# A change to a kernel

A Trainium2 kernel in Tile for eight cores. Each change is traced through the code before it is run; then its result is given, and at the end why.

## The inputs

From the reference program:

~~~python
kernel_name = 'mk_xattn_ffn_d1_seqx_r8_015368'
~~~

The reference program's inputs, by name, type and shape, before any split over the cores:

~~~text
x: bfloat16 [16, 256, 128]
ctx_768: bfloat16 [16, 64, 96]
L0_xattn_Wq: bfloat16 [128, 512]
L0_xattn_Wk: bfloat16 [96, 512]
L0_xattn_Wv: bfloat16 [96, 512]
L0_xattn_Wout: bfloat16 [512, 128]
L0_xattn_bout: bfloat16 [128]
L0_ffn_W_router: bfloat16 [128, 8]
L0_ffn_W_gate: bfloat16 [8, 128, 256]
L0_ffn_b_gate: bfloat16 [8, 256]
L0_ffn_W_up: bfloat16 [8, 128, 256]
L0_ffn_b_up: bfloat16 [8, 256]
L0_ffn_W_out: bfloat16 [8, 256, 128]
L0_ffn_b_out: bfloat16 [8, 128]
~~~

## The kernel

This version passes the check below.

~~~python
import concourse.bass as bass
import concourse.tile as tile
from concourse import mybir
F32 = mybir.dt.float32
F16 = mybir.dt.float16
BF16 = mybir.dt.bfloat16
ACT = mybir.ActivationFunctionType
ALU = mybir.AluOpType
AX = mybir.AxisListType
CORES = ("core_a", "core_b", "hbm")
NB = 2
NT = 4
D = 128
E = 8
def input_shard_spec():
    return {"x": (CORES, None, None), "ctx_768": (CORES, None, None)}
def kernel(tc, ins, outs):
    nc = tc.nc
    out = outs[0]
    x, ctx = ins["x"], ins["ctx_768"]
    with (
        tc.tile_pool(name="const", bufs=1) as cp,
        tc.tile_pool(name="work", bufs=1) as wp,
        tc.tile_pool(name="ps", bufs=8, space=bass.MemoryType.PSUM) as pp,
        nc.allow_low_precision("fp16 softmax weights"),
    ):
        def bank(dt=F32):
            return pp.tile([128, 512 if dt == F32 else 1024], dt, tag="bank", name="bank")
        ctx_s = cp.tile([128, 96], BF16, name="ctx_s")
        nc.sync.dma_start(out=ctx_s[:], in_=ctx[:, :, :].rearrange("b k c -> (b k) c"))
        wk_s = cp.tile([96, 512], BF16, name="wk_s")
        nc.scalar.dma_start(out=wk_s[:], in_=ins["L0_xattn_Wk"][:, :])
        x_s = cp.tile([128, NT, D], BF16, name="x_s")
        nc.sync.dma_start(out=x_s[:].rearrange("p (b t) d -> p b t d", b=2),
                          in_=x[:, :, :].rearrange("b (p t) d -> p b t d", t=2))
        wq_s = cp.tile([128, 512], BF16, name="wq_s")
        nc.scalar.dma_start(out=wq_s[:], in_=ins["L0_xattn_Wq"][:, :])
        wv_s = cp.tile([96, 512], BF16, name="wv_s")
        nc.sync.dma_start(out=wv_s[:], in_=ins["L0_xattn_Wv"][:, :])
        wo_s = cp.tile([128, 4, D], BF16, name="wo_s")
        nc.sync.dma_start(out=wo_s[:], in_=ins["L0_xattn_Wout"][:, :].rearrange("(c p) d -> p c d", p=128))
        raw, row0, wgt = {}, {}, {}
        for nm_, key in (("g", "gate"), ("u", "up")):
            w_ = ins[f"L0_ffn_W_{key}"]
            raw[nm_] = cp.tile([128, E, 256], BF16, name="raw" + nm_)
            row0[nm_] = cp.tile([128, E, 256], BF16, name="row0" + nm_)
            wgt[nm_] = cp.tile([128, E, 256], BF16, name="w" + nm_)
            nc.sync.dma_start(out=row0[nm_][:], in_=w_[:, 0, :].partition_broadcast(128))
            nc.sync.dma_start(out=raw[nm_][:], in_=w_[:, :, :].rearrange("e d m -> d e m"))
            if nm_ == "g":
                bo_s = cp.tile([128, D], BF16, name="bo_s")
                nc.sync.dma_start(out=bo_s[:], in_=ins["L0_xattn_bout"][:].partition_broadcast(128))
                wr_s = cp.tile([128, E], BF16, name="wr_s")
                nc.sync.dma_start(out=wr_s[:], in_=ins["L0_ffn_W_router"][:, :])
                wr0_s = cp.tile([128, E], BF16, name="wr0_s")
                nc.sync.dma_start(out=wr0_s[:], in_=ins["L0_ffn_W_router"][0, :].partition_broadcast(128))
        w2_s = cp.tile([128, E, 2, D], BF16, name="w2_s")
        nc.sync.dma_start(out=w2_s[:], in_=ins["L0_ffn_W_out"][:, :, :].rearrange("e (c p) d -> p e c d", p=128))
        b2_s = cp.tile([E, D], BF16, name="b2_s")
        nc.sync.dma_start(out=b2_s[:], in_=ins["L0_ffn_b_out"][:, :])
        idb = cp.tile([128, 128], BF16, name="idb")
        nc.vector.memset(idb[:], 1.0)
        nc.gpsimd.affine_select(out=idb[:], in_=idb[:], compare_op=ALU.is_equal, fill=0.0, base=0,
                                pattern=[[-1, 128]], channel_multiplier=1)
        mhalf = cp.tile([128, NT], F32, name="mhalf")
        nc.vector.memset(mhalf[:], -0.5)
        hsel = cp.tile([128, 32], F16, name="hsel")
        nc.vector.memset(hsel[:], 0.0)
        nc.vector.memset(hsel[0:64, 0:31:10], 1.0)
        nc.vector.memset(hsel[64:128, 1:32:10], 1.0)
        xn2 = cp.tile([128, NT, D], F32, name="xn2")
        nc.vector.memset(xn2[:, :, 0:1], 1.0)
        idh = cp.tile([128, 128], F16, name="idh")
        nc.vector.tensor_copy(idh[:], idb[:])
        idf = cp.tile([128, 128], F32, name="idf")
        nc.vector.tensor_copy(idf[:], idb[:])
        wo_h = cp.tile([128, 4, D], F16, name="wo_h")
        nc.gpsimd.tensor_copy(wo_h[:], wo_s[:])
        wr_f = cp.tile([128, E], F32, name="wr_f")
        nc.gpsimd.tensor_sub(wr_f[:], wr_s[:], wr0_s[:])
        mv = cp.tile([128, NT, 2], F32, name="mv")
        st1 = cp.tile([128, NT, 6], F32, name="st1")
        rs = cp.tile([128, NT], F32, name="rs")
        for i in range(NT):
            nc.vector.bn_stats(st1[:, i, :], x_s[:, i, :])
            nc.vector.bn_aggr(mv[:, i, :], st1[:, i, :])
        ve = cp.tile([128, NT], F32, name="ve")
        for b in range(NB):
            q = slice(2 * b, 2 * b + 2)
            nc.gpsimd.tensor_scalar(ve[:, q], mv[:, q, 1], 1e-5, None, ALU.add)
            nc.gpsimd.tensor_tensor(rs[:, q], ve[:, q], mhalf[:, 0:2], ALU.pow)
        pt = bank(BF16)
        nc.tensor.transpose(pt[0:96, 0:128], ctx_s[:], idb[:])
        ctxT = cp.tile([96, 128], BF16, name="ctxT")
        nc.vector.tensor_copy(ctxT[:], pt[0:96, 0:128])
        kT = cp.tile([128, 4, 128], F16, name="kT")
        for half in range(2):
            pk = bank()
            for cc in range(2):
                c = 2 * half + cc
                nc.tensor.matmul(pk[:, cc * 128:(cc + 1) * 128], wk_s[:, c * 128:(c + 1) * 128], ctxT[:])
            eng = nc.vector.tensor_copy if half == 0 else nc.scalar.copy
            eng(kT[:, 2 * half:2 * half + 2, :].rearrange("p c n -> p (c n)"), pk[:, 0:256])
        wqT = cp.tile([128, 4, 128], F16, name="wqT")
        for half in range(2):
            pq = bank(BF16)
            for cc in range(2):
                c = 2 * half + cc
                nc.tensor.transpose(pq[:, cc * 128:(cc + 1) * 128], wq_s[:, c * 128:(c + 1) * 128], idb[:])
            eng = nc.vector.tensor_copy if half == 0 else nc.scalar.copy
            eng(wqT[:, 2 * half:2 * half + 2, :].rearrange("p c n -> p (c n)"), pq[:, 0:256])
        g_s = cp.tile([128, NB, 8, 64], F16, name="g_s")
        pgs = [bank(), bank()]
        for c in range(4):
            for j in range(2):
                nc.tensor.matmul(pgs[j][:, c * 128:(c + 1) * 128], wqT[64 * j:64 * j + 64, c, :],
                                 kT[64 * j:64 * j + 64, c, :])
        for j in range(2):
            o = g_s[:].rearrange("p b (c j) k -> p c j b k", j=2)[:, :, j, :, :]
            i_ = pgs[j][:].rearrange("p (c b k) -> p c b k", c=4, b=2)
            if j == 0:
                nc.scalar.activation(o, i_, ACT.Copy, scale=0.125)
            else:
                nc.vector.tensor_scalar(o, i_, 0.125, None, ALU.mult)
        xn = cp.tile([128, NT, D], F16, name="xn")
        xnT = cp.tile([128, NT, 128], F16, name="xnT")
        for b in range(NB):
            px = bank(F16)
            for t in range(2):
                i = 2 * b + t
                nc.vector.tensor_scalar(xn[:, i, :], x_s[:, i, :], mv[:, i, 0:1], rs[:, i:i + 1],
                                        ALU.subtract, ALU.mult)
                nc.tensor.transpose(px[:, t * 128:(t + 1) * 128], xn[:, i, :], idh[:])
            nc.scalar.copy(xnT[:, 2 * b:2 * b + 2, :].rearrange("p t n -> p (t n)"), px[:, 0:256])
        x1h = cp.tile([128, NT, D], F16, name="x1h")
        for nm_, key in (("g", "gate"), ("u", "up")):
            for e in range(E):
                nc.gpsimd.tensor_sub(wgt[nm_][:, e, :], raw[nm_][:, e, :], row0[nm_][:, e, :])
            nc.sync.dma_start(out=wgt[nm_][0:1, :, :], in_=ins[f"L0_ffn_b_{key}"][:, :].unsqueeze(0))
        nm, pT, rh, pTn = {}, {}, {}, {}
        vw = cp.tile([128, NB, 4, D], F16, name="vw")
        xn2T = cp.tile([128, NT, 128], BF16, name="xn2T")
        xf = cp.tile([128, NT, 128], F32, name="xf")
        mv2 = cp.tile([128, NT, 2], F32, name="mv2")
        st2 = cp.tile([128, NT, 6], F32, name="st2")
        rs2 = cp.tile([128, NT], F32, name="rs2")
        ve2 = cp.tile([128, NT], F32, name="ve2")
        def s_max(i):
            b = i // 2
            s = bank()
            nc.tensor.matmul(s[:], xnT[:, i, :], g_s[:, b, :, :].rearrange("p h k -> p (h k)"))
            nm[i] = cp.tile([128, 8], BF16, name=f"nm{i}")
            nc.vector.tensor_reduce(nm[i][:], s[:].rearrange("p (h k) -> p h k", h=8), AX.X, ALU.max, negate=True)
        vT = cp.tile([128, 4, 128], F16, name="vT")
        def values():
            pv = bank()
            for c in range(4):
                nc.tensor.matmul(pv[:, c * 128:(c + 1) * 128], wv_s[:, c * 128:(c + 1) * 128], ctxT[:])
            nc.scalar.copy(vT[:].rearrange("p c n -> p (c n)"), pv[:])
        def values2(b):
            pw = bank()
            for c in range(4):
                for j in range(2):
                    nc.tensor.matmul(pw[64 * j:64 * j + 64, c * 128:(c + 1) * 128],
                                     vT[64 * j:64 * j + 64, c, b * 64:(b + 1) * 64], wo_h[64 * j:64 * j + 64, c, :])
            nc.scalar.copy(vw[:, b, :, :].rearrange("p c d -> p (c d)"), pw[:])
        def st_exp(i):
            b = i // 2
            st = bank()
            for c in range(4):
                o = st[:, c * 128:(c + 1) * 128]
                nc.tensor.matmul(o, g_s[:, b, 2 * c:2 * c + 2, :].rearrange("p h k -> p (h k)"), xnT[:, i, :],
                                 start=(c == 0), stop=False)
            for c in range(4):
                o = st[:, c * 128:(c + 1) * 128]
                for j in range(2):
                    nc.tensor.matmul(o[64 * j:64 * j + 64, :], nm[i][:, 2 * c + j:2 * c + j + 1].to_broadcast([128, 64]),
                                     idb[:], start=False, stop=(c == 3))
            pT[i] = cp.tile([128, 4, 128], F16, name=f"pT{i}")
            nc.scalar.activation(pT[i][:].rearrange("p c n -> p (c n)"), st[:], ACT.Exp)
        def sums(i):
            psm = bank()
            for c in range(4):
                nc.tensor.matmul(psm[:, 0:8], pT[i][:, c, :], hsel[:, c * 8:(c + 1) * 8], start=(c == 0), stop=(c == 3))
            rh[i] = cp.tile([128, 8], F16, name=f"rh{i}")
            nc.vector.reciprocal(rh[i][:], psm[:, 0:8])
        def norm(i):
            rb = bank()
            for c in range(4):
                for j in range(2):
                    nc.tensor.matmul(rb[64 * j:64 * j + 64, c * 128:(c + 1) * 128],
                                     rh[i][:, 2 * c + j:2 * c + j + 1].to_broadcast([128, 64]), idh[:])
            pTn[i] = cp.tile([128, 4, 128], F16, name=f"pTn{i}")
            nc.vector.tensor_tensor(pTn[i][:].rearrange("p c n -> p (c n)"),
                                    pT[i][:].rearrange("p c n -> p (c n)"), rb[:], ALU.mult)
        yb = {}
        nmr = cp.tile([128, NT], F32, name="nmr")
        def av(i):
            b = i // 2
            yb[i] = y = bank()
            y = y[:, 0:128]
            nc.tensor.matmul(y, idb[:], x_s[:, i, :], start=True, stop=False)
            nc.tensor.matmul(y, idb[:], bo_s[:], start=False, stop=False)
            for c in range(4):
                nc.tensor.matmul(y, pTn[i][:, c, :], vw[:, b, c, :], start=False, stop=(c == 3))
            nc.vector.bn_stats(st2[:, i, :], y)
            nc.vector.bn_aggr(mv2[:, i, :], st2[:, i, :])
            nc.gpsimd.tensor_scalar(ve2[:, i:i + 1], mv2[:, i, 1:2], 1e-5, None, ALU.add)
            nc.gpsimd.tensor_tensor(rs2[:, i:i + 1], ve2[:, i:i + 1], mhalf[:, 0:1], ALU.pow)
            nc.vector.scalar_tensor_tensor(nmr[:, i:i + 1], mv2[:, i, 0:1], -1.0, rs2[:, i:i + 1], ALU.mult, ALU.mult)
        def ln2(i):
            y = yb[i]
            nc.scalar.activation(xn2[:, i, 1:128], y[:, 1:128], ACT.Identity, scale=rs2[:, i:i + 1],
                                 bias=nmr[:, i:i + 1])
            p2 = bank()
            nc.tensor.transpose(p2[:, 0:128], xn2[:, i, :], idf[:])
            nc.scalar.copy(x1h[:, i, :], y[:, 0:128])
            nc.scalar.copy(xf[:, i, :], p2[:, 0:128])
            nc.vector.tensor_copy(xn2T[:, i, :], xf[:, i, :])
        stages = [s_max, st_exp, sums, norm, av, ln2]
        for step in range(len(stages) + NT - 1):
            if step == 1:
                values()
            if step == 2:
                values2(0)
                values2(1)
            for i in range(NT):
                k = step - i
                if 0 <= k < len(stages):
                    stages[k](i)
        pl = bank()
        for i in range(NT):
            nc.tensor.matmul(pl[:, i * 8:(i + 1) * 8], xf[:, i, :], wr_f[:])
        lg = cp.tile([128, NT, E], F32, name="lg")
        nc.vector.tensor_copy(lg[:].rearrange("p t e -> p (t e)"), pl[:, 0:NT * E])
        srt = cp.tile([128, NT, 8], F32, name="srt")
        for i in range(NT):
            nc.vector.max(srt[:, i, :], lg[:, i, :])
        dl = cp.tile([128, NT, E], F32, name="dl")
        nc.vector.tensor_tensor(dl[:], lg[:], srt[:, :, 0:1].to_broadcast([128, NT, E]), ALU.subtract)
        ex = cp.tile([128, NT, E], F32, name="ex")
        last_exp = nc.scalar.activation(ex[:], dl[:], ACT.Exp).ins
        mk = cp.tile([128, NT, E], F32, name="mk")
        nc.vector.tensor_tensor(mk[:], lg[:], srt[:, :, 1:2].to_broadcast([128, NT, E]), ALU.is_ge)
        ws = cp.tile([128, NT, E], F32, name="ws")
        nc.vector.tensor_tensor(ws[:], mk[:], ex[:], ALU.mult)
        z = cp.tile([128, NT], F32, name="z")
        nc.vector.tensor_reduce(z[:], ex[:], AX.X, ALU.add)
        z2 = cp.tile([128, NT], F32, name="z2")
        nc.vector.tensor_reduce(z2[:], ws[:], AX.X, ALU.add)
        zz = cp.tile([128, NT], F32, name="zz")
        nc.vector.scalar_tensor_tensor(zz[:], z[:], 1e-8, z2[:], ALU.mult, ALU.add)
        rz = cp.tile([128, NT], F32, name="rz")
        nc.vector.reciprocal(rz[:], zz[:])
        wh = cp.tile([128, NT, E], F16, name="wh")
        nc.vector.tensor_tensor(wh[:], ws[:], rz[:].unsqueeze(2).to_broadcast([128, NT, E]), ALU.mult)
        pwt = bank(F16)
        for i in range(NT):
            nc.tensor.transpose(pwt[0:8, i * 128:(i + 1) * 128], wh[:, i, :], idh[:])
        weT = cp.tile([8, 512], BF16, name="weT")
        nc.scalar.copy(weT[:], pwt[0:8, 0:512])
        xall = xn2T[:].rearrange("p t n -> p (t n)")
        yf = bank()
        nc.tensor.matmul(yf[:], idh[:], x1h[:].rearrange("p t d -> p (t d)"), start=True, stop=False)
        wbd = cp.tile([128, E, 512], BF16, name="wbd")
        for e in range(1, E):
            nc.sync.dma_start(out=wbd[:, e, :], in_=weT[e:e + 1, :].unsqueeze(1).to_broadcast([1, 128, 512]))
        sg, xw, h = {}, {}, {}
        def gate(e):
            sg[e] = cp.tile([128, 2, 512], BF16, name=f"sg{e}")
            for c in range(2):
                pg = bank()
                nc.tensor.matmul(pg[:], wgt["g"][:, e, c * 128:(c + 1) * 128], xall)
                a = nc.scalar.activation(sg[e][:, c, :], pg[:], ACT.Silu).ins
                if e == 0:
                    tc.add_manual_dep(a, last_exp.name, mybir.DependencyInfo(
                        mybir.DependencyClass.NoSync, mybir.DependencyReason.DATA), reason="one table switch")
        def scaled(e):
            xw[e] = cp.tile([128, 512], BF16, name=f"xw{e}")
            if e == 0:
                wb = bank()
                for i in range(NT):
                    nc.tensor.matmul(wb[:, i * 128:(i + 1) * 128], wh[:, i, e:e + 1].to_broadcast([128, 128]), idh[:])
                nc.vector.tensor_tensor(xw[e][:], xall, wb[:], ALU.mult)
            else:
                nc.vector.tensor_tensor(xw[e][:], xall, wbd[:, e, :], ALU.mult)
        def up(e):
            h[e] = cp.tile([128, 2, 512], BF16, name=f"h{e}")
            for c in range(2):
                pu = bank()
                nc.tensor.matmul(pu[:], wgt["u"][:, e, c * 128:(c + 1) * 128], xw[e][:])
                nc.vector.tensor_tensor(h[e][:, c, :], pu[:], sg[e][:, c, :], ALU.mult)
        def down(e):
            for i in range(NT):
                o = yf[:, i * 128:(i + 1) * 128]
                if e == 0:
                    nc.tensor.matmul(o, weT[:, i * 128:(i + 1) * 128], b2_s[:], start=False, stop=False)
                for c in range(2):
                    nc.tensor.matmul(o, h[e][:, c, i * 128:(i + 1) * 128], w2_s[:, e, c, :],
                                     start=False, stop=(e == E - 1 and i == NT - 1 and c == 1))
        gate(0)
        gate(1)
        scaled(0)
        for e in range(E):
            if e + 2 < E:
                gate(e + 2)
            if e + 1 < E:
                scaled(e + 1)
            up(e)
            if e > 0:
                down(e - 1)
        down(E - 1)
        mine = cp.tile([128, NT, D], BF16, name="mine")
        nc.vector.tensor_copy(mine[:, 0:2, :].rearrange("p t d -> p (t d)"), yf[:, 0:256])
        nc.scalar.copy(mine[:, 2:4, :].rearrange("p t d -> p (t d)"), yf[:, 256:512])
        every = cp.tile([128, 8, 512], BF16, name="every")
        with tc.collective(replica_groups=[list(range(8))], shared_outs=[every[:]], sems=1) as cc:
            (recv,) = cc.sems
            inc = cc.remote_dma_broadcast_einops(every[:], mine[:].rearrange("p t d -> p (t d)"),
                                                 remote_sem=recv, repeat="R p f -> S p R f")
            cc.wait_inc(recv, inc, acquire=[every[:]])
        ov = out[:, :, :].rearrange("r (p t) d -> p r (t d)", t=2)
        src = every[:].rearrange("p r (b f) -> p (r b) f", b=2)
        for k, eng in enumerate((nc.sync, nc.scalar)):
            eng.dma_start(out=ov[:, 8 * k:8 * k + 8, :], in_=src[:, 8 * k:8 * k + 8, :])
~~~

## The check

Each version is built for the chip and then run in the instruction-level simulator with its race detector on. The run must end, and the outputs must be finite and agree with the reference within bounds. A version can fail by a data race, a semaphore race, a deadlock, NaN or inf, wrong values, a read of memory that it has not written, or a refusal by the build. The simulator fills memory that was never written with NaN and refuses most reads of bytes that still belong to an earlier tile. Tile gives a tile its slot at its first write; tiles of one tag take their slots in the order in which the code first writes them, while other ready work may be reordered; a deadlock over slots is found when the kernel is built.

## Change 1, to the kernel above

~~~diff
--- before.py
+++ after.py
@@ -12,312 +12,398 @@
 NT = 4
 D = 128
 E = 8
+PE_BROADCASTS = 3
 def input_shard_spec():
     return {"x": (CORES, None, None), "ctx_768": (CORES, None, None)}
+class InOrder:
+    def __init__(self, tc, engine):
+        self._tc, self._engine = tc, engine
+    def __getattr__(self, name):
+        call = getattr(self._engine, name)
+        def issue(*args, **kwargs):
+            ins = call(*args, **kwargs)
+            self._tc.keep_in_program_order(ins)
+            return ins
+        return issue
 def kernel(tc, ins, outs):
     nc = tc.nc
     out = outs[0]
     x, ctx = ins["x"], ins["ctx_768"]
+    sp, act, dve, pool, pe = (InOrder(tc, e) for e in (nc.sync, nc.scalar, nc.vector, nc.gpsimd, nc.tensor))
     with (
         tc.tile_pool(name="const", bufs=1) as cp,
-        tc.tile_pool(name="work", bufs=1) as wp,
-        tc.tile_pool(name="ps", bufs=8, space=bass.MemoryType.PSUM) as pp,
+        tc.tile_pool(name="ps", bufs=7, space=bass.MemoryType.PSUM) as pp,
+        tc.tile_pool(name="psy", bufs=1, space=bass.MemoryType.PSUM) as yp,
         nc.allow_low_precision("fp16 softmax weights"),
     ):
         def bank(dt=F32):
             return pp.tile([128, 512 if dt == F32 else 1024], dt, tag="bank", name="bank")
-        ctx_s = cp.tile([128, 96], BF16, name="ctx_s")
-        nc.sync.dma_start(out=ctx_s[:], in_=ctx[:, :, :].rearrange("b k c -> (b k) c"))
-        wk_s = cp.tile([96, 512], BF16, name="wk_s")
-        nc.scalar.dma_start(out=wk_s[:], in_=ins["L0_xattn_Wk"][:, :])
-        x_s = cp.tile([128, NT, D], BF16, name="x_s")
-        nc.sync.dma_start(out=x_s[:].rearrange("p (b t) d -> p b t d", b=2),
-                          in_=x[:, :, :].rearrange("b (p t) d -> p b t d", t=2))
-        wq_s = cp.tile([128, 512], BF16, name="wq_s")
-        nc.scalar.dma_start(out=wq_s[:], in_=ins["L0_xattn_Wq"][:, :])
-        wv_s = cp.tile([96, 512], BF16, name="wv_s")
-        nc.sync.dma_start(out=wv_s[:], in_=ins["L0_xattn_Wv"][:, :])
-        wo_s = cp.tile([128, 4, D], BF16, name="wo_s")
-        nc.sync.dma_start(out=wo_s[:], in_=ins["L0_xattn_Wout"][:, :].rearrange("(c p) d -> p c d", p=128))
+        def sb(shape, dt, name):
+            return cp.tile(shape, dt, name=name)
+        ctx_s = sb([128, 96], BF16, "ctx_s")
+        sp.dma_start(out=ctx_s[:], in_=ctx[:, :, :].rearrange("b k c -> (b k) c"))
+        wk_s = sb([96, 512], BF16, "wk_s")
+        act.dma_start(out=wk_s[:], in_=ins["L0_xattn_Wk"][:, :])
+        x_s = sb([128, NT, D], BF16, "x_s")
+        sp.dma_start(out=x_s[:].rearrange("p (b t) d -> p b t d", b=2),
+                     in_=x[:, :, :].rearrange("b (p t) d -> p b t d", t=2))
+        wq_s = sb([128, 512], BF16, "wq_s")
+        act.dma_start(out=wq_s[:], in_=ins["L0_xattn_Wq"][:, :])
+        wv_s = sb([96, 512], BF16, "wv_s")
+        sp.dma_start(out=wv_s[:], in_=ins["L0_xattn_Wv"][:, :])
+        wo_s = sb([128, 4, D], BF16, "wo_s")
+        sp.dma_start(out=wo_s[:], in_=ins["L0_xattn_Wout"][:, :].rearrange("(c p) d -> p c d", p=128))
         raw, row0, wgt = {}, {}, {}
         for nm_, key in (("g", "gate"), ("u", "up")):
             w_ = ins[f"L0_ffn_W_{key}"]
-            raw[nm_] = cp.tile([128, E, 256], BF16, name="raw" + nm_)
-            row0[nm_] = cp.tile([128, E, 256], BF16, name="row0" + nm_)
-            wgt[nm_] = cp.tile([128, E, 256], BF16, name="w" + nm_)
-            nc.sync.dma_start(out=row0[nm_][:], in_=w_[:, 0, :].partition_broadcast(128))
-            nc.sync.dma_start(out=raw[nm_][:], in_=w_[:, :, :].rearrange("e d m -> d e m"))
+            raw[nm_] = sb([128, E, 256], BF16, "raw" + nm_)
+            row0[nm_] = sb([128, E, 256], BF16, "row0" + nm_)
+            wgt[nm_] = sb([128, E, 256], BF16, "w" + nm_)
+            sp.dma_start(out=row0[nm_][:], in_=w_[:, 0, :].partition_broadcast(128))
+            sp.dma_start(out=raw[nm_][:], in_=w_[:, :, :].rearrange("e d m -> d e m"))
             if nm_ == "g":
-                bo_s = cp.tile([128, D], BF16, name="bo_s")
-                nc.sync.dma_start(out=bo_s[:], in_=ins["L0_xattn_bout"][:].partition_broadcast(128))
-                wr_s = cp.tile([128, E], BF16, name="wr_s")
-                nc.sync.dma_start(out=wr_s[:], in_=ins["L0_ffn_W_router"][:, :])
-                wr0_s = cp.tile([128, E], BF16, name="wr0_s")
-                nc.sync.dma_start(out=wr0_s[:], in_=ins["L0_ffn_W_router"][0, :].partition_broadcast(128))
-        w2_s = cp.tile([128, E, 2, D], BF16, name="w2_s")
-        nc.sync.dma_start(out=w2_s[:], in_=ins["L0_ffn_W_out"][:, :, :].rearrange("e (c p) d -> p e c d", p=128))
-        b2_s = cp.tile([E, D], BF16, name="b2_s")
-        nc.sync.dma_start(out=b2_s[:], in_=ins["L0_ffn_b_out"][:, :])
-        idb = cp.tile([128, 128], BF16, name="idb")
-        nc.vector.memset(idb[:], 1.0)
-        nc.gpsimd.affine_select(out=idb[:], in_=idb[:], compare_op=ALU.is_equal, fill=0.0, base=0,
-                                pattern=[[-1, 128]], channel_multiplier=1)
-        mhalf = cp.tile([128, NT], F32, name="mhalf")
-        nc.vector.memset(mhalf[:], -0.5)
-        hsel = cp.tile([128, 32], F16, name="hsel")
-        nc.vector.memset(hsel[:], 0.0)
-        nc.vector.memset(hsel[0:64, 0:31:10], 1.0)
-        nc.vector.memset(hsel[64:128, 1:32:10], 1.0)
-        xn2 = cp.tile([128, NT, D], F32, name="xn2")
-        nc.vector.memset(xn2[:, :, 0:1], 1.0)
-        idh = cp.tile([128, 128], F16, name="idh")
-        nc.vector.tensor_copy(idh[:], idb[:])
-        idf = cp.tile([128, 128], F32, name="idf")
-        nc.vector.tensor_copy(idf[:], idb[:])
-        wo_h = cp.tile([128, 4, D], F16, name="wo_h")
-        nc.gpsimd.tensor_copy(wo_h[:], wo_s[:])
-        wr_f = cp.tile([128, E], F32, name="wr_f")
-        nc.gpsimd.tensor_sub(wr_f[:], wr_s[:], wr0_s[:])
-        mv = cp.tile([128, NT, 2], F32, name="mv")
-        st1 = cp.tile([128, NT, 6], F32, name="st1")
-        rs = cp.tile([128, NT], F32, name="rs")
-        for i in range(NT):
-            nc.vector.bn_stats(st1[:, i, :], x_s[:, i, :])
-            nc.vector.bn_aggr(mv[:, i, :], st1[:, i, :])
-        ve = cp.tile([128, NT], F32, name="ve")
+                bo_s = sb([128, D], BF16, "bo_s")
+                sp.dma_start(out=bo_s[:], in_=ins["L0_xattn_bout"][:].partition_broadcast(128))
+                wr_s = sb([128, E], BF16, "wr_s")
+                sp.dma_start(out=wr_s[:], in_=ins["L0_ffn_W_router"][:, :])
+                wr0_s = sb([128, E], BF16, "wr0_s")
+                sp.dma_start(out=wr0_s[:], in_=ins["L0_ffn_W_router"][0, :].partition_broadcast(128))
+        w2_s = sb([128, E, 2, D], BF16, "w2_s")
+        sp.dma_start(out=w2_s[:], in_=ins["L0_ffn_W_out"][:, :, :].rearrange("e (c p) d -> p e c d", p=128))
+        b2_s = sb([E, D], BF16, "b2_s")
+        sp.dma_start(out=b2_s[:], in_=ins["L0_ffn_b_out"][:, :])
+        idb = sb([128, 128], BF16, "idb")
+        dve.memset(idb[:], 1.0)
+        pool.affine_select(out=idb[:], in_=idb[:], compare_op=ALU.is_equal, fill=0.0, base=0,
+                           pattern=[[-1, 128]], channel_multiplier=1)
+        junk = sb([128, 128], BF16, "junk")
+        dve.memset(junk[:], 0.0)
+        mhalf = sb([128, NT], F32, "mhalf")
+        dve.memset(mhalf[:], -0.5)
+        hsel = sb([128, 32], F16, "hsel")
+        dve.memset(hsel[:], 0.0)
+        dve.memset(hsel[0:64, 0:31:10], 1.0)
+        dve.memset(hsel[64:128, 1:32:10], 1.0)
+        xn2 = sb([128, NT, D], F32, "xn2")
+        dve.memset(xn2[:, :, 0:1], 1.0)
+        idh = sb([128, 128], F16, "idh")
+        dve.tensor_copy(idh[:], idb[:])
+        idf = sb([128, 128], F32, "idf")
+        dve.tensor_copy(idf[:], idb[:])
+        warm = bank()
+        def keep_warm(n):
+            for _ in range(n):
+                pe.matmul(warm[:, 0:128], junk[:], junk[:])
+        keep_warm(16)
+        pt = bank(BF16)
+        pe.transpose(pt[0:96, 0:128], ctx_s[:], idb[:])
+        ctxT = sb([96, 128], BF16, "ctxT")
+        dve.tensor_copy(ctxT[:], pt[0:96, 0:128])
+        pk = bank()
+        for c in range(4):
+            pe.matmul(pk[:, c * 128:(c + 1) * 128], wk_s[:, c * 128:(c + 1) * 128], ctxT[:])
+        kT = sb([128, 4, 128], F16, "kT")
+        act.copy(kT[:].rearrange("p c n -> p (c n)"), pk[:])
+        mv = sb([128, NT, 2], F32, "mv")
+        st1 = sb([128, NT, 6], F32, "st1")
+        ve = sb([128, NT], F32, "ve")
+        rs = sb([128, NT], F32, "rs")
         for b in range(NB):
             q = slice(2 * b, 2 * b + 2)
-            nc.gpsimd.tensor_scalar(ve[:, q], mv[:, q, 1], 1e-5, None, ALU.add)
-            nc.gpsimd.tensor_tensor(rs[:, q], ve[:, q], mhalf[:, 0:2], ALU.pow)
-        pt = bank(BF16)
-        nc.tensor.transpose(pt[0:96, 0:128], ctx_s[:], idb[:])
-        ctxT = cp.tile([96, 128], BF16, name="ctxT")
-        nc.vector.tensor_copy(ctxT[:], pt[0:96, 0:128])
-        kT = cp.tile([128, 4, 128], F16, name="kT")
-        for half in range(2):
-            pk = bank()
-            for cc in range(2):
-                c = 2 * half + cc
-                nc.tensor.matmul(pk[:, cc * 128:(cc + 1) * 128], wk_s[:, c * 128:(c + 1) * 128], ctxT[:])
-            eng = nc.vector.tensor_copy if half == 0 else nc.scalar.copy
-            eng(kT[:, 2 * half:2 * half + 2, :].rearrange("p c n -> p (c n)"), pk[:, 0:256])
-        wqT = cp.tile([128, 4, 128], F16, name="wqT")
-        for half in range(2):
-            pq = bank(BF16)
-            for cc in range(2):
-                c = 2 * half + cc
-                nc.tensor.transpose(pq[:, cc * 128:(cc + 1) * 128], wq_s[:, c * 128:(c + 1) * 128], idb[:])
-            eng = nc.vector.tensor_copy if half == 0 else nc.scalar.copy
-            eng(wqT[:, 2 * half:2 * half + 2, :].rearrange("p c n -> p (c n)"), pq[:, 0:256])
-        g_s = cp.tile([128, NB, 8, 64], F16, name="g_s")
+            for i in (2 * b, 2 * b + 1):
+                dve.bn_stats(st1[:, i, :], x_s[:, i, :])
+            for i in (2 * b, 2 * b + 1):
+                dve.bn_aggr(mv[:, i, :], st1[:, i, :])
+            pool.tensor_scalar(ve[:, q], mv[:, q, 1], 1e-5, None, ALU.add)
+            pool.tensor_tensor(rs[:, q], ve[:, q], mhalf[:, 0:2], ALU.pow)
+        keep_warm(4)
+        wqT = sb([128, 4, 128], F16, "wqT")
+        pq = bank(BF16)
+        for c in range(4):
+            pe.transpose(pq[:, c * 128:(c + 1) * 128], wq_s[:, c * 128:(c + 1) * 128], idb[:])
+        dve.tensor_copy(wqT[:].rearrange("p c n -> p (c n)"), pq[:, 0:512])
+        pv = bank()
+        for c in range(4):
+            pe.matmul(pv[:, c * 128:(c + 1) * 128], wv_s[:, c * 128:(c + 1) * 128], ctxT[:])
+        vT = sb([128, 4, 128], F16, "vT")
+        act.copy(vT[:].rearrange("p c n -> p (c n)"), pv[:])
+        keep_warm(4)
+        g_s = sb([128, NB, 8, 64], F16, "g_s")
         pgs = [bank(), bank()]
         for c in range(4):
             for j in range(2):
-                nc.tensor.matmul(pgs[j][:, c * 128:(c + 1) * 128], wqT[64 * j:64 * j + 64, c, :],
-                                 kT[64 * j:64 * j + 64, c, :])
-        for j in range(2):
-            o = g_s[:].rearrange("p b (c j) k -> p c j b k", j=2)[:, :, j, :, :]
-            i_ = pgs[j][:].rearrange("p (c b k) -> p c b k", c=4, b=2)
-            if j == 0:
-                nc.scalar.activation(o, i_, ACT.Copy, scale=0.125)
-            else:
-                nc.vector.tensor_scalar(o, i_, 0.125, None, ALU.mult)
-        xn = cp.tile([128, NT, D], F16, name="xn")
-        xnT = cp.tile([128, NT, 128], F16, name="xnT")
-        for b in range(NB):
+                pe.matmul(pgs[j][:, c * 128:(c + 1) * 128], wqT[64 * j:64 * j + 64, c, :],
+                          kT[64 * j:64 * j + 64, c, :])
+        g_out = [g_s[:].rearrange("p b (c j) k -> p c j b k", j=2)[:, :, j, :, :] for j in range(2)]
+        g_in = [pgs[j][:].rearrange("p (c b k) -> p c b k", c=4, b=2) for j in range(2)]
+        act.activation(g_out[0], g_in[0], ACT.Copy, scale=0.125)
+        xn = sb([128, NT, D], F16, "xn")
+        xnT = sb([128, NT, 128], F16, "xnT")
+        def normalize(i):
+            dve.tensor_scalar(xn[:, i, :], x_s[:, i, :], mv[:, i, 0:1], rs[:, i:i + 1], ALU.subtract, ALU.mult)
+        def xn_transpose(b):
             px = bank(F16)
             for t in range(2):
-                i = 2 * b + t
-                nc.vector.tensor_scalar(xn[:, i, :], x_s[:, i, :], mv[:, i, 0:1], rs[:, i:i + 1],
-                                        ALU.subtract, ALU.mult)
-                nc.tensor.transpose(px[:, t * 128:(t + 1) * 128], xn[:, i, :], idh[:])
-            nc.scalar.copy(xnT[:, 2 * b:2 * b + 2, :].rearrange("p t n -> p (t n)"), px[:, 0:256])
-        x1h = cp.tile([128, NT, D], F16, name="x1h")
-        for nm_, key in (("g", "gate"), ("u", "up")):
-            for e in range(E):
-                nc.gpsimd.tensor_sub(wgt[nm_][:, e, :], raw[nm_][:, e, :], row0[nm_][:, e, :])
-            nc.sync.dma_start(out=wgt[nm_][0:1, :, :], in_=ins[f"L0_ffn_b_{key}"][:, :].unsqueeze(0))
-        nm, pT, rh, pTn = {}, {}, {}, {}
-        vw = cp.tile([128, NB, 4, D], F16, name="vw")
-        xn2T = cp.tile([128, NT, 128], BF16, name="xn2T")
-        xf = cp.tile([128, NT, 128], F32, name="xf")
-        mv2 = cp.tile([128, NT, 2], F32, name="mv2")
-        st2 = cp.tile([128, NT, 6], F32, name="st2")
-        rs2 = cp.tile([128, NT], F32, name="rs2")
-        ve2 = cp.tile([128, NT], F32, name="ve2")
+                pe.transpose(px[:, t * 128:(t + 1) * 128], xn[:, 2 * b + t, :], idh[:])
+            act.copy(xnT[:, 2 * b:2 * b + 2, :].rearrange("p t n -> p (t n)"), px[:, 0:256])
+        normalize(0)
+        normalize(1)
+        dve.tensor_scalar(g_out[1], g_in[1], 0.125, None, ALU.mult)
+        normalize(2)
+        normalize(3)
+        wo_h = sb([128, 4, D], F16, "wo_h")
+        pool.tensor_copy(wo_h[:], wo_s[:])
+        def fold_row0(nm_, es):
+            for e in es:
+                pool.tensor_sub(wgt[nm_][:, e, :], raw[nm_][:, e, :], row0[nm_][:, e, :])
+        def bias_row(nm_, key):
+            sp.dma_start(out=wgt[nm_][0:1, :, :], in_=ins[f"L0_ffn_b_{key}"][:, :].unsqueeze(0))
+        nm, pT, rh, pTn, st, yb = {}, {}, {}, {}, {}, {}
+        vw = sb([128, NB, 4, D], F16, "vw")
+        x1h = sb([128, NT, D], F16, "x1h")
+        xn2T = sb([128, NT, 128], BF16, "xn2T")
+        xf = sb([128, NT, 128], F32, "xf")
+        mv2 = sb([128, NT, 2], F32, "mv2")
+        st2 = sb([128, NT, 6], F32, "st2")
+        rs2 = sb([128, NT], F32, "rs2")
+        ve2 = sb([128, NT], F32, "ve2")
+        nmr = sb([128, NT], F32, "nmr")
         def s_max(i):
-            b = i // 2
             s = bank()
-            nc.tensor.matmul(s[:], xnT[:, i, :], g_s[:, b, :, :].rearrange("p h k -> p (h k)"))
-            nm[i] = cp.tile([128, 8], BF16, name=f"nm{i}")
-            nc.vector.tensor_reduce(nm[i][:], s[:].rearrange("p (h k) -> p h k", h=8), AX.X, ALU.max, negate=True)
-        vT = cp.tile([128, 4, 128], F16, name="vT")
-        def values():
-            pv = bank()
-            for c in range(4):
-                nc.tensor.matmul(pv[:, c * 128:(c + 1) * 128], wv_s[:, c * 128:(c + 1) * 128], ctxT[:])
-            nc.scalar.copy(vT[:].rearrange("p c n -> p (c n)"), pv[:])
-        def values2(b):
+            pe.matmul(s[:], xnT[:, i, :], g_s[:, i // 2, :, :].rearrange("p h k -> p (h k)"))
+            nm[i] = sb([128, 8], BF16, f"nm{i}")
+            dve.tensor_reduce(nm[i][:], s[:].rearrange("p (h k) -> p h k", h=8), AX.X, ALU.max, negate=True)
+        def values(b):
             pw = bank()
             for c in range(4):
                 for j in range(2):
-                    nc.tensor.matmul(pw[64 * j:64 * j + 64, c * 128:(c + 1) * 128],
-                                     vT[64 * j:64 * j + 64, c, b * 64:(b + 1) * 64], wo_h[64 * j:64 * j + 64, c, :])
-            nc.scalar.copy(vw[:, b, :, :].rearrange("p c d -> p (c d)"), pw[:])
-        def st_exp(i):
-            b = i // 2
-            st = bank()
-            for c in range(4):
-                o = st[:, c * 128:(c + 1) * 128]
-                nc.tensor.matmul(o, g_s[:, b, 2 * c:2 * c + 2, :].rearrange("p h k -> p (h k)"), xnT[:, i, :],
-                                 start=(c == 0), stop=False)
-            for c in range(4):
-                o = st[:, c * 128:(c + 1) * 128]
+                    pe.matmul(pw[64 * j:64 * j + 64, c * 128:(c + 1) * 128],
+                              vT[64 * j:64 * j + 64, c, b * 64:(b + 1) * 64], wo_h[64 * j:64 * j + 64, c, :])
+            act.copy(vw[:, b, :, :].rearrange("p c d -> p (c d)"), pw[:])
+        def s_t(i):
+            st[i] = bank()
+            for c in range(4):
+                pe.matmul(st[i][:, c * 128:(c + 1) * 128],
+                          g_s[:, i // 2, 2 * c:2 * c + 2, :].rearrange("p h k -> p (h k)"), xnT[:, i, :],
+                          start=(c == 0), stop=False)
+        def minus_max(i):
+            for c in range(4):
                 for j in range(2):
-                    nc.tensor.matmul(o[64 * j:64 * j + 64, :], nm[i][:, 2 * c + j:2 * c + j + 1].to_broadcast([128, 64]),
-                                     idb[:], start=False, stop=(c == 3))
-            pT[i] = cp.tile([128, 4, 128], F16, name=f"pT{i}")
-            nc.scalar.activation(pT[i][:].rearrange("p c n -> p (c n)"), st[:], ACT.Exp)
+                    pe.matmul(st[i][64 * j:64 * j + 64, c * 128:(c + 1) * 128],
+                              nm[i][:, 2 * c + j:2 * c + j + 1].to_broadcast([128, 64]), idb[:],
+                              start=False, stop=(c == 3))
+            pT[i] = sb([128, 4, 128], F16, f"pT{i}")
+            act.activation(pT[i][:].rearrange("p c n -> p (c n)"), st[i][:], ACT.Exp)
         def sums(i):
-            psm = bank()
-            for c in range(4):
-                nc.tensor.matmul(psm[:, 0:8], pT[i][:, c, :], hsel[:, c * 8:(c + 1) * 8], start=(c == 0), stop=(c == 3))
-            rh[i] = cp.tile([128, 8], F16, name=f"rh{i}")
-            nc.vector.reciprocal(rh[i][:], psm[:, 0:8])
-        def norm(i):
-            rb = bank()
+            yb[i] = bank()
+            for c in range(4):
+                pe.matmul(yb[i][:, 384:392], pT[i][:, c, :], hsel[:, c * 8:(c + 1) * 8], start=(c == 0), stop=(c == 3))
+        def recip(i):
+            rh[i] = sb([128, 8], F16, f"rh{i}")
+            dve.reciprocal(rh[i][:], yb[i][:, 384:392])
+        rb = {}
+        def recip_b(i):
+            rb[i] = bank()
             for c in range(4):
                 for j in range(2):
-                    nc.tensor.matmul(rb[64 * j:64 * j + 64, c * 128:(c + 1) * 128],
-                                     rh[i][:, 2 * c + j:2 * c + j + 1].to_broadcast([128, 64]), idh[:])
-            pTn[i] = cp.tile([128, 4, 128], F16, name=f"pTn{i}")
-            nc.vector.tensor_tensor(pTn[i][:].rearrange("p c n -> p (c n)"),
-                                    pT[i][:].rearrange("p c n -> p (c n)"), rb[:], ALU.mult)
-        yb = {}
-        nmr = cp.tile([128, NT], F32, name="nmr")
+                    pe.matmul(rb[i][64 * j:64 * j + 64, c * 128:(c + 1) * 128],
+                              rh[i][:, 2 * c + j:2 * c + j + 1].to_broadcast([128, 64]), idh[:])
+        def scale_p(i):
+            pTn[i] = sb([128, 4, 128], F16, f"pTn{i}")
+            dve.tensor_tensor(pTn[i][:].rearrange("p c n -> p (c n)"),
+                              pT[i][:].rearrange("p c n -> p (c n)"), rb[i][:], ALU.mult)
         def av(i):
-            b = i // 2
-            yb[i] = y = bank()
-            y = y[:, 0:128]
-            nc.tensor.matmul(y, idb[:], x_s[:, i, :], start=True, stop=False)
-            nc.tensor.matmul(y, idb[:], bo_s[:], start=False, stop=False)
-            for c in range(4):
-                nc.tensor.matmul(y, pTn[i][:, c, :], vw[:, b, c, :], start=False, stop=(c == 3))
-            nc.vector.bn_stats(st2[:, i, :], y)
-            nc.vector.bn_aggr(mv2[:, i, :], st2[:, i, :])
-            nc.gpsimd.tensor_scalar(ve2[:, i:i + 1], mv2[:, i, 1:2], 1e-5, None, ALU.add)
-            nc.gpsimd.tensor_tensor(rs2[:, i:i + 1], ve2[:, i:i + 1], mhalf[:, 0:1], ALU.pow)
-            nc.vector.scalar_tensor_tensor(nmr[:, i:i + 1], mv2[:, i, 0:1], -1.0, rs2[:, i:i + 1], ALU.mult, ALU.mult)
-        def ln2(i):
-            y = yb[i]
-            nc.scalar.activation(xn2[:, i, 1:128], y[:, 1:128], ACT.Identity, scale=rs2[:, i:i + 1],
-                                 bias=nmr[:, i:i + 1])
-            p2 = bank()
-            nc.tensor.transpose(p2[:, 0:128], xn2[:, i, :], idf[:])
-            nc.scalar.copy(x1h[:, i, :], y[:, 0:128])
-            nc.scalar.copy(xf[:, i, :], p2[:, 0:128])
-            nc.vector.tensor_copy(xn2T[:, i, :], xf[:, i, :])
-        stages = [s_max, st_exp, sums, norm, av, ln2]
-        for step in range(len(stages) + NT - 1):
-            if step == 1:
-                values()
-            if step == 2:
-                values2(0)
-                values2(1)
-            for i in range(NT):
-                k = step - i
-                if 0 <= k < len(stages):
-                    stages[k](i)
+            y = yb[i][:, 0:128]
+            pe.matmul(y, idb[:], x_s[:, i, :], start=True, stop=False)
+            pe.matmul(y, idb[:], bo_s[:], start=False, stop=False)
+            for c in range(4):
+                pe.matmul(y, pTn[i][:, c, :], vw[:, i // 2, c, :], start=False, stop=(c == 3))
+        def stats(i):
+            dve.bn_stats(st2[:, i, :], yb[i][:, 0:128])
+            dve.bn_aggr(mv2[:, i, :], st2[:, i, :])
+            pool.tensor_scalar(ve2[:, i:i + 1], mv2[:, i, 1:2], 1e-5, None, ALU.add)
+            pool.tensor_tensor(rs2[:, i:i + 1], ve2[:, i:i + 1], mhalf[:, 0:1], ALU.pow)
+            pool.scalar_tensor_tensor(nmr[:, i:i + 1], mv2[:, i, 0:1], -1.0, rs2[:, i:i + 1], ALU.mult, ALU.mult)
+        def normalize2(i):
+            act.activation(xn2[:, i, 1:128], yb[i][:, 1:128], ACT.Identity, scale=rs2[:, i:i + 1],
+                           bias=nmr[:, i:i + 1])
+        def transpose2(i):
+            pe.transpose(yb[i][:, 128:256], xn2[:, i, :], idf[:])
+            act.copy(xf[:, i, :], yb[i][:, 128:256])
+        def cast2(i):
+            dve.tensor_copy(xn2T[:, i, :], xf[:, i, :])
+        def keep_x1(i):
+            act.copy(x1h[:, i, :], yb[i][:, 0:128])
+        xn_transpose(0)
+        s_max(0)
+        s_max(1)
+        s_t(0)
+        xn_transpose(1)
+        values(0)
+        minus_max(0)
+        s_t(1)
+        s_max(2)
+        values(1)
+        minus_max(1)
+        fold_row0("g", range(3))
+        sums(0)
+        recip(0)
+        s_max(3)
+        s_t(2)
+        recip_b(0)
+        minus_max(2)
+        sums(1)
+        recip(1)
+        scale_p(0)
+        s_t(3)
+        av(0)
+        recip_b(1)
+        minus_max(3)
+        silu0 = sb([128, 1], BF16, "silu0")
+        act.activation(silu0[:], mhalf[:, 0:1], ACT.Silu)
+        sums(2)
+        recip(2)
+        recip_b(2)
+        fold_row0("g", range(3, 4))
+        stats(0)
+        scale_p(1)
+        av(1)
+        sums(3)
+        recip(3)
+        recip_b(3)
+        fold_row0("g", range(4, 5))
+        stats(1)
+        scale_p(2)
+        normalize2(0)
+        av(2)
+        transpose2(0)
+        fold_row0("g", range(5, 6))
+        stats(2)
+        scale_p(3)
+        normalize2(1)
+        av(3)
+        transpose2(1)
+        cast2(0)
+        stats(3)
+        cast2(1)
+        wr_f = sb([128, E], F32, "wr_f")
+        pool.tensor_sub(wr_f[:], wr_s[:], wr0_s[:])
+        normalize2(2)
+        transpose2(2)
+        cast2(2)
+        normalize2(3)
+        transpose2(3)
+        cast2(3)
+        fold_row0("g", range(6, 8))
+        bias_row("g", "gate")
+        fold_row0("u", range(8))
+        bias_row("u", "up")
         pl = bank()
         for i in range(NT):
-            nc.tensor.matmul(pl[:, i * 8:(i + 1) * 8], xf[:, i, :], wr_f[:])
-        lg = cp.tile([128, NT, E], F32, name="lg")
-        nc.vector.tensor_copy(lg[:].rearrange("p t e -> p (t e)"), pl[:, 0:NT * E])
-        srt = cp.tile([128, NT, 8], F32, name="srt")
-        for i in range(NT):
-            nc.vector.max(srt[:, i, :], lg[:, i, :])
-        dl = cp.tile([128, NT, E], F32, name="dl")
-        nc.vector.tensor_tensor(dl[:], lg[:], srt[:, :, 0:1].to_broadcast([128, NT, E]), ALU.subtract)
-        ex = cp.tile([128, NT, E], F32, name="ex")
-        last_exp = nc.scalar.activation(ex[:], dl[:], ACT.Exp).ins
-        mk = cp.tile([128, NT, E], F32, name="mk")
-        nc.vector.tensor_tensor(mk[:], lg[:], srt[:, :, 1:2].to_broadcast([128, NT, E]), ALU.is_ge)
-        ws = cp.tile([128, NT, E], F32, name="ws")
-        nc.vector.tensor_tensor(ws[:], mk[:], ex[:], ALU.mult)
-        z = cp.tile([128, NT], F32, name="z")
-        nc.vector.tensor_reduce(z[:], ex[:], AX.X, ALU.add)
-        z2 = cp.tile([128, NT], F32, name="z2")
-        nc.vector.tensor_reduce(z2[:], ws[:], AX.X, ALU.add)
-        zz = cp.tile([128, NT], F32, name="zz")
-        nc.vector.scalar_tensor_tensor(zz[:], z[:], 1e-8, z2[:], ALU.mult, ALU.add)
-        rz = cp.tile([128, NT], F32, name="rz")
-        nc.vector.reciprocal(rz[:], zz[:])
-        wh = cp.tile([128, NT, E], F16, name="wh")
-        nc.vector.tensor_tensor(wh[:], ws[:], rz[:].unsqueeze(2).to_broadcast([128, NT, E]), ALU.mult)
-        pwt = bank(F16)
-        for i in range(NT):
-            nc.tensor.transpose(pwt[0:8, i * 128:(i + 1) * 128], wh[:, i, :], idh[:])
-        weT = cp.tile([8, 512], BF16, name="weT")
-        nc.scalar.copy(weT[:], pwt[0:8, 0:512])
+            pe.matmul(pl[:, i * 8:(i + 1) * 8], xf[:, i, :], wr_f[:])
+        lg = sb([128, NT, E], F32, "lg")
+        dve.tensor_copy(lg[:].rearrange("p t e -> p (t e)"), pl[:, 0:NT * E])
         xall = xn2T[:].rearrange("p t n -> p (t n)")
-        yf = bank()
-        nc.tensor.matmul(yf[:], idh[:], x1h[:].rearrange("p t d -> p (t d)"), start=True, stop=False)
-        wbd = cp.tile([128, E, 512], BF16, name="wbd")
-        for e in range(1, E):
-            nc.sync.dma_start(out=wbd[:, e, :], in_=weT[e:e + 1, :].unsqueeze(1).to_broadcast([1, 128, 512]))
+        yf = yp.tile([128, 512], F32, name="yf")
         sg, xw, h = {}, {}, {}
         def gate(e):
-            sg[e] = cp.tile([128, 2, 512], BF16, name=f"sg{e}")
+            sg[e] = sb([128, 2, 512], BF16, f"sg{e}")
             for c in range(2):
                 pg = bank()
-                nc.tensor.matmul(pg[:], wgt["g"][:, e, c * 128:(c + 1) * 128], xall)
-                a = nc.scalar.activation(sg[e][:, c, :], pg[:], ACT.Silu).ins
-                if e == 0:
-                    tc.add_manual_dep(a, last_exp.name, mybir.DependencyInfo(
-                        mybir.DependencyClass.NoSync, mybir.DependencyReason.DATA), reason="one table switch")
+                pe.matmul(pg[:], wgt["g"][:, e, c * 128:(c + 1) * 128], xall)
+                act.activation(sg[e][:, c, :], pg[:], ACT.Silu)
+        srt = sb([128, NT, 8], F32, "srt")
+        for i in range(NT):
+            dve.max(srt[:, i, :], lg[:, i, :])
+        dl = sb([128, NT, E], F32, "dl")
+        dve.tensor_tensor(dl[:], lg[:], srt[:, :, 0:1].to_broadcast([128, NT, E]), ALU.subtract)
+        mk = sb([128, NT, E], F32, "mk")
+        dve.tensor_tensor(mk[:], lg[:], srt[:, :, 1:2].to_broadcast([128, NT, E]), ALU.is_ge)
+        gate(0)
+        th = sb([128, NT, E], F32, "th")
+        act.activation(th[:], dl[:], ACT.Tanh, scale=0.5)
+        gate(1)
+        gate(2)
+        om = sb([128, NT, E], F32, "om")
+        dve.tensor_scalar(om[:], th[:], -1.0, 1.0, ALU.mult, ALU.add)
+        ro = sb([128, NT, E], F32, "ro")
+        dve.reciprocal(ro[:], om[:])
+        ex = sb([128, NT, E], F32, "ex")
+        dve.scalar_tensor_tensor(ex[:], th[:], 1.0, ro[:], ALU.add, ALU.mult)
+        ws = sb([128, NT, E], F32, "ws")
+        dve.tensor_tensor(ws[:], mk[:], ex[:], ALU.mult)
+        z = sb([128, NT], F32, "z")
+        dve.tensor_reduce(z[:], ex[:], AX.X, ALU.add)
+        z2 = sb([128, NT], F32, "z2")
+        dve.tensor_reduce(z2[:], ws[:], AX.X, ALU.add)
+        zz = sb([128, NT], F32, "zz")
+        dve.scalar_tensor_tensor(zz[:], z[:], 1e-8, z2[:], ALU.mult, ALU.add)
+        rz = sb([128, NT], F32, "rz")
+        dve.reciprocal(rz[:], zz[:])
+        wh = sb([128, NT, E], F16, "wh")
+        dve.tensor_tensor(wh[:], ws[:], rz[:].unsqueeze(2).to_broadcast([128, NT, E]), ALU.mult)
         def scaled(e):
-            xw[e] = cp.tile([128, 512], BF16, name=f"xw{e}")
-            if e == 0:
+            xw[e] = sb([128, 512], BF16, f"xw{e}")
+            if e < PE_BROADCASTS:
                 wb = bank()
                 for i in range(NT):
-                    nc.tensor.matmul(wb[:, i * 128:(i + 1) * 128], wh[:, i, e:e + 1].to_broadcast([128, 128]), idh[:])
-                nc.vector.tensor_tensor(xw[e][:], xall, wb[:], ALU.mult)
+                    pe.matmul(wb[:, i * 128:(i + 1) * 128], wh[:, i, e:e + 1].to_broadcast([128, 128]), idh[:])
+                dve.tensor_tensor(xw[e][:], xall, wb[:], ALU.mult)
             else:
-                nc.vector.tensor_tensor(xw[e][:], xall, wbd[:, e, :], ALU.mult)
+                dve.tensor_tensor(xw[e][:], xall, wbd[:, e, :], ALU.mult)
         def up(e):
-            h[e] = cp.tile([128, 2, 512], BF16, name=f"h{e}")
+            h[e] = sb([128, 2, 512], BF16, f"h{e}")
             for c in range(2):
                 pu = bank()
-                nc.tensor.matmul(pu[:], wgt["u"][:, e, c * 128:(c + 1) * 128], xw[e][:])
-                nc.vector.tensor_tensor(h[e][:, c, :], pu[:], sg[e][:, c, :], ALU.mult)
+                pe.matmul(pu[:], wgt["u"][:, e, c * 128:(c + 1) * 128], xw[e][:])
+                if c == 1 and e >= 1:
+                    us = sb([128, 512], BF16, f"us{e}")
+                    act.copy(us[:], pu[:])
+                    u_mult[e] = us[:]
+                else:
+                    dve.tensor_tensor(h[e][:, c, :], pu[:], sg[e][:, c, :], ALU.mult)
+        u_mult = {}
+        def up2(e):
+            if e in u_mult:
+                dve.tensor_tensor(h[e][:, 1, :], u_mult[e], sg[e][:, 1, :], ALU.mult)
         def down(e):
             for i in range(NT):
                 o = yf[:, i * 128:(i + 1) * 128]
-                if e == 0:
-                    nc.tensor.matmul(o, weT[:, i * 128:(i + 1) * 128], b2_s[:], start=False, stop=False)
                 for c in range(2):
-                    nc.tensor.matmul(o, h[e][:, c, i * 128:(i + 1) * 128], w2_s[:, e, c, :],
-                                     start=False, stop=(e == E - 1 and i == NT - 1 and c == 1))
-        gate(0)
-        gate(1)
+                    pe.matmul(o, h[e][:, c, i * 128:(i + 1) * 128], w2_s[:, e, c, :],
+                              start=False, stop=(e == E - 1 and i == NT - 1 and c == 1))
         scaled(0)
-        for e in range(E):
+        pwt = bank(F16)
+        for i in range(NT):
+            pe.transpose(pwt[0:8, i * 128:(i + 1) * 128], wh[:, i, :], idh[:])
+        weT = sb([8, 512], BF16, "weT")
+        act.copy(weT[:], pwt[0:8, 0:512])
+        wbd = sb([128, E, 512], BF16, "wbd")
+        for e in range(PE_BROADCASTS, E):
+            sp.dma_start(out=wbd[:, e, :], in_=weT[e:e + 1, :].unsqueeze(1).to_broadcast([1, 128, 512]))
+        for i in range(NT):
+            keep_x1(i)
+        scaled(1)
+        up(0)
+        pe.matmul(yf[:], idh[:], x1h[:].rearrange("p t d -> p (t d)"), start=True, stop=False)
+        for i in range(NT):
+            pe.matmul(yf[:, i * 128:(i + 1) * 128], weT[:, i * 128:(i + 1) * 128], b2_s[:], start=False, stop=False)
+        for e in range(1, E):
             if e + 2 < E:
                 gate(e + 2)
             if e + 1 < E:
                 scaled(e + 1)
             up(e)
-            if e > 0:
-                down(e - 1)
+            down(e - 1)
+            up2(e)
         down(E - 1)
-        mine = cp.tile([128, NT, D], BF16, name="mine")
-        nc.vector.tensor_copy(mine[:, 0:2, :].rearrange("p t d -> p (t d)"), yf[:, 0:256])
-        nc.scalar.copy(mine[:, 2:4, :].rearrange("p t d -> p (t d)"), yf[:, 256:512])
-        every = cp.tile([128, 8, 512], BF16, name="every")
+        mine = sb([128, 512], BF16, "mine")
+        dve.tensor_copy(mine[:, 0:256], yf[:, 0:256])
+        dve.tensor_copy(mine[:, 256:512], yf[:, 256:512])
+        every = sb([128, 8, 512], BF16, "every")
         with tc.collective(replica_groups=[list(range(8))], shared_outs=[every[:]], sems=1) as cc:
             (recv,) = cc.sems
-            inc = cc.remote_dma_broadcast_einops(every[:], mine[:].rearrange("p t d -> p (t d)"),
-                                                 remote_sem=recv, repeat="R p f -> S p R f")
+            inc = cc.remote_dma_broadcast_einops(every[:], mine[:], remote_sem=recv, repeat="R p f -> S p R f")
             cc.wait_inc(recv, inc, acquire=[every[:]])
         ov = out[:, :, :].rearrange("r (p t) d -> p r (t d)", t=2)
         src = every[:].rearrange("p r (b f) -> p (r b) f", b=2)
~~~

### Trace

1. Hunks in order.
 - `PE_BROADCASTS = 3` and `InOrder`: calls on five engines gain `keep_in_program_order(ins)`.
 - Pools: `work` goes; tag `bank` falls from 8 slots to 7; `psy` adds one PSUM slot for `yf`.
 - Setup: `junk` and `warm` matmuls, single-bank `pk` and `pq`, `pv` moved up, `normalize` split out.
 - Attention: hand-ordered stages. `yb[i]` holds sums (cols 384:392), y (0:128) and the transpose (128:256). `nmr` moves to gpsimd. `fold_row0` is spread out.
 - Router: Exp becomes Tanh; `silu0` is added.
 - FFN: three PE broadcasts, `us{e}` copies, `up2`, bias matmuls out of `down`, `keep_x1` late.
 - Tail: `mine` is flat, both halves copied on VectorE.

2. PSUM total: 7 slots of 2 KiB plus one for `yf` make 8 banks, 16 KiB per partition, which is exactly the size. `bank(BF16)` and `bank(F16)` are 1024 × 2 = 2 KiB, one bank each. It fits.

3. With fixed queues and 7 slots, can a first write wait on something behind it? Every `bank` tile is first written by TensorE, so slot order is PE order. The opening tiles are warm, pt, pk, pq, pv, pgs0, pgs1: seven. The eighth, px0, needs a release. `warm` ends at the `keep_warm(4)` before `pgs`, and pt is freed by the `ctxT` copy; both lie earlier. `pgs[1]` is freed by a VectorE op behind `normalize(0)` and `normalize(1)`, which need only `x_s`, `mv` and `rs`. This part is clear.

4. Middle trip. PE order is px0, s0, s1, st0, px1, pw0, minus_max(0), st1, s2, pw1, minus_max(1), yb0, s3, st2, rb0, minus_max(2), yb1, st3, av(0), rb1, minus_max(3), yb2, rb2, av(1), yb3, rb3. VectorE order is nm0, nm1, nm2, recip0, nm3, recip1, scale_p(0), recip2, stats(0), scale_p(1), recip3, stats(1), scale_p(2). At rb1, rb0 is gone, since `av(0)` before it needs `pTn[0]`. Held there are yb0, yb1, st2, st3 and rb1, at most five once earlier tiles drain. At yb3, `av(1)` has already needed `scale_p(1)`, so rb1 is free; yb0 to yb3, rb2 and rb3 make six. That leaves one of the seven slots free, and av(2) and av(3) come before the next `bank` tile, `pl`.

5. Does LN2 cross the queues? VectorE: stats(2), scale_p(3), cast2(0), stats(3). PE: av(2), transpose2(0), av(3), transpose2(1). ScalarE: normalize2(0), xf0, normalize2(1), xf1. `cast2(0)` needs xf0, which needs `transpose2(0)`, issued after av(2), whose `scale_p(2)` is earlier on VectorE. `stats(3)` needs av(3), whose `scale_p(3)` is earlier too. GpSimd's `ve2`, `rs2`, `nmr` stand between folds that need only loaded weights. No loop forms.

6. The yb tiles stay until `keep_x1`, which comes after three gates, `scaled(0)` and `pwt`. Are three slots enough? `pl` is freed by `lg`; each `pg` by its Silu. `act.activation(th[:], dl[:], ACT.Tanh, scale=0.5)` sits between gates 0 and 1, and `dl` needs only `lg` and `srt`. wb0 is freed by the `xw[0]` multiply, pwt by the `weT` copy. All of those consumers follow work already issued on PE, so three slots suffice.

7. Does sharing a yb bank damage values? `sums(i)` ends before `av(i)`, which depends on `rh[i]` through rb and `pTn`; so `recip` has read 384:392 before `start=True` on y. The later `transpose2` into 128:256 may clear bits over the whole bank, but the Trainium skill's PSUM page says only bits are cleared, never data. No accumulation into y follows, and `keep_x1` reads intact bytes. As to a bank conflict, stats, normalize2, transpose and the copies form a data chain: stats gives `nmr`, that gives `xn2`, that the transpose, that xf. Tile also orders pairs of engines in one bank.

8. `st[i]` now stays open across other matmuls. `start=(c == 0)` clears its bank once, cols of c=1..3 overwrite on clear bits, and `minus_max` adds. The matmuls in between go to other banks, so the sum stands.

9. New operands. `pool.scalar_tensor_tensor` takes `mv2`, `rs2` and `nmr`, all SBUF, so the no-PSUM rule for GpSimd is met. The Trainium skill does not say whether that op is refused there. `wr_f` is made on GpSimd before `pl` reads it. `silu0` reads `mhalf`, written at setup; nobody reads `silu0`. `junk` is memset before `keep_warm`. `warm` is only written.

10. Router maths: t = tanh(dl/2), `om` = 1 − t, `ex` = (t + 1)/(1 − t) = e^dl. For the maximum, dl = 0, giving 1. For very negative dl, t nears −1, so `om` nears 2 and ex nears 0. No division by zero arises, since dl ≤ 0. `z2` includes the 1, so `rz` is finite.

11. FFN loop. Gates 0, 1, 2 come first; e=1 issues gate(3), e=5 gate(7), e=6 none. `scaled`: 0 and 1 explicit, e=1 gives 2 (PE), e=2 gives 3 from `wbd`, e=6 gives 7. The DMA fills `wbd` slices 3 to 7, and no read touches 0 to 2. `u_mult = {}` is bound before the first `up(0)` call. For e=0, c=1 is multiplied directly. For e=1, `us1` is written by ScalarE and `up2(1)` fills `h[1][:,1]` before `down(1)` at e=2. For e=7, `up2(7)` precedes `down(7)`. Every h half is written before its reader.

12. `yf`: the x1 matmul with `start=True` covers 512 columns, after four `keep_x1` copies. The four bias matmuls then add, and `down` runs e=0 to 7 with `start=False`. Bias once, x1 once. Banks in a trip are two pg, at most one wb and two pu, freed by Silu, multiply or `us` copy; seven cover it.

13. `bias_row` writes row 0 of `wgt` after all folds of that key, on code order and Tile's write dependency; `gate(0)` follows it. `wr_f` row 0 is zero, so the column of ones in `xn2` adds nothing to the router.

14. Whether `keep_in_program_order` takes the object returned by a call is not shown; that is the unseen line. `mine` [128, 512] is the shape the broadcast had, and every column is written.

15. Weighing: no fault was followed to a failure. The riskiest new access is `keep_x1` reading yb after `transpose2` wrote the same bank; it closes on bits-not-data and Tile's bank ordering. What is left is the GpSimd op and the ordering helper at build. The forecast is a pass.

Verdict before the run: it passes the check (chance of passing: 84 in 100).

### Result

The version was refused by the build.

~~~text
ValueError: I-418: Engine Pool is invalid for TensorScalarPtr instruction. Must be DVE. A scalar_tensor_tensor runs only on the Vector engine (DVE), and the compiler refuses the program. Use nc.vector.scalar_tensor_tensor
~~~

## Trying a fix

The build refuses a TensorScalarPtr instruction on Pool: the message says that a scalar_tensor_tensor runs only on DVE. Change 1 moved one there. The last line of `stats(i)` is `pool.scalar_tensor_tensor(nmr[:, i:i + 1], ...)`, and `pool` wraps `nc.gpsimd`; the passing kernel computed `nmr` with `nc.vector`. Step 9 checked the operands' memory and left the op's engine open. The other two uses, for `ex` and `zz`, already go through `dve`, and the other Pool op kinds occur in the passing kernel. A repair has to compute -mean times `rs2` with an accepted instruction. Two Pool ops would also give the product, but the fault is this line's engine alone, so that one name changes; `ve2` and `rs2` stay on Pool and `dve` keeps program order.

~~~diff
--- before.py
+++ after.py
@@ -224,5 +224,5 @@
             pool.tensor_scalar(ve2[:, i:i + 1], mv2[:, i, 1:2], 1e-5, None, ALU.add)
             pool.tensor_tensor(rs2[:, i:i + 1], ve2[:, i:i + 1], mhalf[:, 0:1], ALU.pow)
-            pool.scalar_tensor_tensor(nmr[:, i:i + 1], mv2[:, i, 0:1], -1.0, rs2[:, i:i + 1], ALU.mult, ALU.mult)
+            dve.scalar_tensor_tensor(nmr[:, i:i + 1], mv2[:, i, 0:1], -1.0, rs2[:, i:i + 1], ALU.mult, ALU.mult)
         def normalize2(i):
             act.activation(xn2[:, i, 1:128], yb[i][:, 1:128], ACT.Identity, scale=rs2[:, i:i + 1],
~~~

The refused instruction now goes to DVE with the operands that passed there before. Its queue gains a wait on Pool's `rs2`, which needs `bn_aggr`, issued earlier, and folds of loaded weights, so no cycle forms. No tile or bank is added: at `yb[3]` and `rb[3]` at most six of seven slots are in use. The remaining risk is a second fault that the refusal hid, in the queue ordering or the shared `yb` banks; it looks small. Chance of passing: 87 in 100.

The patched version passed the check.

The run confirms that VectorE takes the op and that nothing the refusal hid fails the check; the patched version was not run on a chip. The patch cures the fault. It gives up one part of the change, `nmr` on GpSimd: `scale_p(i + 1)` now stands behind an `nmr` that waits for `rs2`. A Pool `tensor_tensor` and `tensor_scalar` pair would keep that part, but no run tested it.

## Why change 1 failed

The engine decides, and operands, shapes and memories play no part: an op may be built only for an engine that has it. The rule comes from the build's message, and it leaves VectorE alone for this op. `InOrder` does not soften it, for it forwards the call to the engine it wraps. Before the change the line was protected by its engine, `nc.vector`.

On a chip. The build refuses this version, so no program exists and nothing reaches a chip.

The trace in hindsight. Step 9 stood on the fault. It named `pool.scalar_tensor_tensor`, checked that `mv2`, `rs2` and `nmr` lie in SBUF and left open whether the op is refused there; step 15 listed it as a remainder and still forecast a pass.

The diff gave the warning: the passing kernel uses gpsimd only for `affine_select`, `tensor_copy`, `tensor_sub`, `tensor_scalar` and `tensor_tensor`, so the moved op was the one kind without a precedent there.

Smaller points. Step 14 calls the helper an unseen line and step 15 counts it as a build risk; the patched version passes with it unchanged. Step 7 gives a wrong reason for a right conclusion: the `start=True` matmul of `av(i)` reads only `idb` and `x_s`, so it does not depend on `rh[i]` through `pTn[i]`. The fixed TensorE order already puts it after `recip(i)`, because `recip_b(i)`, which reads `rh[i]`, stands before `av(i)`.

To carry over. When a change moves an instruction to another engine, check that the new engine may run that very op, besides checking its operands' memory; `scalar_tensor_tensor` runs only on the Vector engine.
